# A change to a kernel

A Trainium2 kernel in raw Bass. Each change is traced through the code before it is run; then its result is given, and at the end why.

## The inputs

From the reference program:

~~~python
kernel_name = 'mk_flamingo_gated_d2_seqx_r8_1ddd31'
~~~

The reference program's inputs, by name, type and shape:

~~~text
x: float32 [8, 256, 256]
ctx_2048: float32 [8, 64, 256]
mask_1xSxS2_ff0: float32 [1, 256, 64]
g_xattn: float32 [2]
g_ffn: float32 [2]
L0_xattn_Wq: float32 [256, 2048]
L0_xattn_bq: float32 [2048]
L0_xattn_Wk: float32 [256, 512]
L0_xattn_bk: float32 [512]
L0_xattn_Wv: float32 [256, 512]
L0_xattn_bv: float32 [512]
L0_xattn_Wo: float32 [2048, 256]
L0_xattn_qn_w: float32 [128]
L0_xattn_kn_w: float32 [128]
L0_ffn_wq: float32 [256, 2048]
L0_ffn_bq: float32 [2048]
L0_ffn_wk: float32 [256, 2048]
L0_ffn_bk: float32 [2048]
L0_ffn_wv: float32 [256, 2048]
L0_ffn_bv: float32 [2048]
L0_ffn_wo: float32 [2048, 256]
L0_ffn_bo: float32 [256]
L0_ffn_ln1_w: float32 [256]
L0_ffn_ln1_b: float32 [256]
L0_ffn_ln2_w: float32 [256]
L0_ffn_ln2_b: float32 [256]
L0_ffn_w_gate: float32 [256, 4]
L0_ffn_we1: float32 [4, 256, 256]
L0_ffn_be1: float32 [4, 256]
L0_ffn_we2: float32 [4, 256, 256]
L0_ffn_be2: float32 [4, 256]
L1_xattn_wq: float32 [256, 2048]
L1_xattn_wk: float32 [256, 512]
L1_xattn_wv: float32 [256, 512]
L1_xattn_wo: float32 [2048, 256]
L1_xattn_wk_ctx: float32 [256, 512]
L1_xattn_wv_ctx: float32 [256, 512]
L1_xattn_q_norm_w: float32 [128]
L1_xattn_k_norm_w: float32 [128]
L1_ffn_gate_w: float32 [704, 256]
L1_ffn_up_w: float32 [704, 256]
L1_ffn_down_w: float32 [256, 704]
L1_ffn_gate_s: float32 [704]
L1_ffn_up_s: float32 [704]
L1_ffn_down_s: float32 [256]
~~~

## The kernel

This version passes the check below. Parts that the changes do not touch are left out, as marked.

~~~python
from collections import namedtuple
from contextlib import ExitStack
import numpy as np
import concourse.bass as bass
from concourse import mybir
F32 = mybir.dt.float32
F32R = mybir.dt.float32r
ALU = mybir.AluOpType
ACT = mybir.ActivationFunctionType
AX = mybir.AxisListType
P = 128
B, S, D = 8, 256, 256
SC = 64
T = S // P
KD = D // P
HD = 128
NH, NKV = 16, 4
G = 4
HG = NH // G
GW = HG * HD
E = 4
NI = G * B
# ... lines 23 to 31 left out
def pos(n):
    return max(n, 0) if isinstance(n, int) else n
# ... lines 34 to 40 left out
def build(nc, d, out, spill, stop=99):
    ctx = ExitStack()
    with ctx:
# ... lines 44 to 53 left out
        def sb(name, shape, dt=F32, where=ctx):
            return where.enter_context(nc.sbuf_tensor(name, shape, dt))
# ... lines 56 to 120 left out
        def layer_norm(name, double=False, affine=None, after=None):
# ... lines 122 to 217 left out
            def act(e):
                def body(i, s, _):
                    e.wait_ge(s_tr, i + 1)
                    if affine is None:
                        e.activation(XTh[:, :, columns(i)], pT[:, s, :].rearrange("p (k n) -> p k n", k=KD),
                                     ACT.Copy).then_inc(s_hi, 1)
                    else:
# ... lines 225 to 231 left out
                        e.activation(XTh[:, :, columns(i)], xa[:, s], ACT.Copy).then_inc(s_hi, 1)
# ... lines 233 to 239 left out
        def context(name, scope, wk, wv, KT, w_col, bk=None, VT=None, bv=None, VC=None, first_stream=None):
# ... lines 241 to 286 left out
            def dve(e):
                for c in range(NC):
# ... lines 289 to 300 left out
                    e.tensor_tensor(v, v, bc(ss[:, s, :], 2, HD), ALU.mult).then_inc(s_kn, 1)
                phase_end(e, name)
            def pool(e):
                for c in range(NC):
# ... lines 305 to 307 left out
                    e.tensor_tensor(sq[:, s, :], kb[:, s, :], kb[:, s, :], ALU.mult).then_inc(s_sq, 1)
                    e.wait_ge(s_ss, c + 1)
                    e.tensor_scalar(ss[:, s, :], ss[:, s, :], 1.0 / HD, 1e-6, ALU.mult, ALU.add).then_inc(s_p, 1)
# ... lines 311 to 317 left out
            def act(e):
# ... lines 319 to 329 left out
                for c in range(NC):
                    e.wait_ge(s_t, c + 1)
                    e.activation(KT[:, :, c * P:(c + 1) * P],
                                 pT[:, c % 2, :].rearrange("p (h n) -> p h n", h=NKV),
                                 ACT.Copy, scale=w_col[:, 0:1]).then_inc(s_te, 1)
# ... lines 335 to 354 left out
        def cross_attention_0():
# ... lines 356 to 370 left out
            def pre_dve(e):
                e.wait_ge(s_c, 80)
                e.tensor_tensor(wcol[:, 2:3], wcol[:, 0:1], wcol[:, 1:2], ALU.mult).then_inc(s_w, 1)
# ... lines 374 to 405 left out
            def pool(e):
                def vs(i):
# ... lines 408 to 412 left out
                    e.tensor_tensor(VSl[:, :], src, VSh[:, :].bitcast(F32), ALU.subtract).then_inc(q["vs"], 1)
                def norms(i, s):
                    e.wait_ge(q["sq"], T * i + T)
                    e.wait_ge(q["s1"], pos(i - 1))
                    e.tensor_scalar(rq[:, s], ssq[:, :, :], HD * 1e-6, None, ALU.add).then_inc(q["rqa"], 1)
# ... lines 418 to 436 left out
            def pe(e):
# ... lines 438 to 446 left out
                def vw(i, hp):
                    e.wait_ge(q["vs"], i // 2 + 1)
# ... lines 449 to 454 left out
                def q_tr(i, s):
                    for t in range(T):
                        e.wait_ge(q["qb"], T * i + t + 1)
                        e.wait_ge(q["te"], pos(T * (i - 1) + t + 1))
                        for h in range(HG):
                            ins = e.transpose(pT[:, t, h * P:(h + 1) * P], qb[:, s, t, h * HD:(h + 1) * HD],
                                              ident[:, :])
                        ins.then_inc(q["tr"], 1)
                def scores(i):
                    e.wait_ge(q["te"], T * i + T)
                    e.wait_ge(q["s1"], i)
                    g, b = i // 8, i % 8
                    for t in range(T):
                        for h in range(HG):
                            c = (t * HG + h) * SC
                            ins = e.matmul(pS[:, 0, c:c + SC], qT[:, h, t * P:(t + 1) * P],
                                           KT[:, ds(g), ds(b * SC, SC)], start=True, stop=True)
                    ins.then_inc(q["sc"], 1)
                def p_tr(i):
                    e.wait_ge(q["pn"], i + 1)
                    e.wait_ge(q["pte"], i)
                    for hp in range(2):
                        for t in range(T):
                            c = (hp * T + t) * P
                            ins = e.transpose(pS[:, 1, c:c + P],
                                              PB[:, t, 2 * hp:2 * hp + 2, :].rearrange("p h k -> p (h k)"),
                                              ident[:, :])
                    ins.then_inc(q["pt"], 1)
# ... lines 483 to 517 left out
            def act(e):
                def q_ev(i, t):
                    e.wait_ge(q["tr"], T * i + t + 1)
                    e.wait_ge(q["sc"], i)
                    e.activation(qT[:, :, t * P:(t + 1) * P],
                                 pT[:, t, :].rearrange("p (h n) -> p h n", h=HG), ACT.Copy
                                 ).then_inc(q["te"], 1)
                def squares(i, s, t):
# ... lines 526 to 528 left out
                    for h in range(HG):
                        x = slice(h * HD, (h + 1) * HD)
                        ins = e.activation(sq[:, t, x], qb[:, s, t, x], ACT.Square, accum_out=ssq[:, t, h:h + 1])
                    ins.then_inc(q["sq"], 1)
                def exp(i):
                    e.wait_ge(q["s3"], i + 1)
                    e.activation(PB[:, :, :, :], PB[:, :, :, :], ACT.Exp).then_inc(q["ex"], 1)
                def vw_ev(i, hp):
                    e.wait_ge(q["vw"], i + hp + 1)
                    e.wait_ge(q["f"], i)
                    for r in range(2):
                        for par in range(2):
                            ins = e.activation(VW[par * SC:(par + 1) * SC, r, hp, :],
                                               pO[r * SC:(r + 1) * SC, par * D:(par + 1) * D], ACT.Copy)
                    ins.then_inc(q["vwe"], 1)
                def body(i, s, nxt):
                    first, last = i == 0, i == NI - 1
# ... lines 546 to 558 left out
                    exp(i)
# ... lines 560 to 562 left out
                    if not (i >= NI - 2):
# ... lines 564 to 568 left out
                    e.activation(PT[:, :, :], pS[:, 1, :].rearrange("p (a n) -> p a n", a=2), ACT.Copy
                                 ).then_inc(q["pte"], 1)
                    if not (i >= NI - 2):
                        squares(i + 2, s, 1)
                in_order(e, NI, body, 24)
                phase_end(e, name)
            def dve(e):
# ... lines 576 to 581 left out
                def softmax(i, s, two_more):
# ... lines 583 to 585 left out
                    e.tensor_tensor(PB[:, :, :, :].rearrange("p t h k -> p (t h) k"),
                                    pS[:, 0, :].rearrange("p (a k) -> p a k", k=SC),
                                    bc(rq[:, s].rearrange("p t h -> p (t h)"), 2, SC), ALU.mult
# ... lines 589 to 596 left out
                    e.tensor_tensor(PB[:, :, :, :], PB[:, :, :, :], bc(mx[:, :, :], 3, SC), ALU.subtract
# ... lines 598 to 605 left out
                    e.tensor_tensor(PB[:, :, :, :], PB[:, :, :, :], bc(sm[:, :, :], 3, SC), ALU.mult
                                    ).then_inc(q["pn"], 1)
                def add_out(i):
# ... lines 609 to 611 left out
                    e.scalar_tensor_tensor(r, pF[:, :].rearrange("p (t n) -> p t n", t=T), tanhg[:, 0:1], r,
                                           ALU.mult, ALU.add).then_inc(q["acc"], 1)
                def body(i, s, nxt):
                    first, last = i == 0, i == NI - 1
# ... lines 616 to 619 left out
                    two_more = not (i >= NI - 2)
# ... lines 621 to 627 left out
                in_order(e, NI, body, 24)
# ... lines 629 to 633 left out
        def self_attention(name, scope, w_here, cw_here, w_next, cw_next):
# ... lines 635 to 638 left out
            cosT = sb(name + "_cos", [P, T, HD], F32, scope)
            sinT = sb(name + "_sin", [P, T, HD], F32, scope)
# ... lines 641 to 658 left out
            names = ("raw0", "raw1", "hi", "split", "proj", "taken", "rot", "rotb", "rope", "tr", "te", "sc",
                     "sct", "ex", "rs", "pn", "pv", "oth", "ot", "f", "acc", "const", "bias0", "bias1",
# ... lines 661 to 666 left out
            def at_p(i, h):
                return NT + PER * i + (h if i == NI - 1 else (0, 1, 4, 7)[h])
# ... lines 669 to 673 left out
            def sp(e):
# ... lines 675 to 684 left out
                for i in range(NI):
# ... lines 686 to 696 left out
            def pe(e):
                def proj(i, n):
# ... lines 699 to 704 left out
                    for k in range(KD):
                        cc = slice(w0 + k * GW, w0 + (k + 1) * GW)
# ... lines 707 to 709 left out
                def qk_tr(i, n):
# ... lines 711 to 714 left out
                    for h in range(HG):
                        ins = e.transpose(pT[:, c % 2, h * P:(h + 1) * P],
                                          x[:, n // 2, h * HD:(h + 1) * HD], ident[:, :])
                    ins.then_inc(q["tr"], 1)
                def scores(i, h):
                    e.wait_ge(q["te"], at_qk(i, NT - 1) + 1)
                    e.wait_ge(q["sct"], pos(HG * i + h - 1))
                    for t in range(T):
                        ins = e.matmul(pS[:, h % 2, OFF[t]:OFF[t] + WID[t]], qT[:, h, t * P:(t + 1) * P],
                                       kT[:, h, 0:WID[t]], start=True, stop=True)
                    ins.then_inc(q["sc"], 1)
                def p_tr(i, h):
                    c = at_p(i, h)
                    e.wait_ge(q["pn"], HG * i + h + 1)
                    e.wait_ge(q["te"], pos(c - 1))
                    for j in range(3):
                        ins = e.transpose(pT[:, c % 2, j * P:(j + 1) * P], PB[:, h, j * P:(j + 1) * P],
                                          ident[:, :])
                    ins.then_inc(q["tr"], 1)
                def attend(i, h):
                    e.wait_ge(q["te"], at_p(i, h) + 1)
                    e.wait_ge(q["ot"], HG * i + h)
                    if h == 0:
                        e.wait_ge(q["taken"], NQ * i + NQ)
                    v = slice(h * HD, (h + 1) * HD)
                    e.matmul(pO[:, 0:S], V[:, i % 2, 0, v], PT[:, h % 2, 0:S], start=True, stop=False)
                    e.matmul(pO[:, P:S], V[:, i % 2, 1, v], PT[:, h % 2, S:S + P], start=False, stop=True
                             ).then_inc(q["pv"], 1)
                def out_proj(i, t):
# ... lines 744 to 747 left out
                    r = slice(t * P, (t + 1) * P)
                    for h in range(HG):
                        cc = slice(WO + h * D, WO + (h + 1) * D)
# ... lines 751 to 759 left out
                scores(0, 0)
                proj(1, 1)
                scores(0, 1)
                proj(1, 2)
                proj(1, 3)
                for i in range(NI):
                    j, k = i + 1, i + 2
                    one, two = j < NI, k < NI
                    p_tr(i, 0)
                    scores(i, 2)
                    if one:
                        proj(j, 4)
                    attend(i, 0)
                    if one:
                        proj(j, 5)
                    p_tr(i, 1)
                    scores(i, 3)
                    if one:
# ... lines 778 to 781 left out
                    attend(i, 1)
                    if i:
                        out_proj(i - 1, 1)
                    p_tr(i, 2)
                    if one:
                        qk_tr(j, 2)
                        qk_tr(j, 3)
                    if two:
                        proj(k, 0)
                    attend(i, 2)
                    if one:
                        scores(j, 0)
                    if two:
                        proj(k, 1)
                    p_tr(i, 3)
                    if one:
                        scores(j, 1)
                    if two:
                        proj(k, 2)
                    attend(i, 3)
                    if two:
                        proj(k, 3)
                for t in range(T):
                    out_proj(NI - 1, t)
                phase_end(e, name)
            def act(e):
                def qk_ev(i, n):
# ... lines 809 to 811 left out
                    e.activation((kT if n % 2 else qT)[:, :, (n // 2) * P:(n // 2 + 1) * P],
                                 pT[:, c % 2, :].rearrange("p (h n) -> p h n", h=HG), ACT.Copy
                                 ).then_inc(q["te"], 1)
                def p_ev(i, h):
                    c = at_p(i, h)
                    e.wait_ge(q["tr"], c + 1)
                    e.wait_ge(q["pv"], pos(HG * i + h - 1))
                    e.activation(PT[:, h % 2, :], pT[:, c % 2, 0:SW], ACT.Copy).then_inc(q["te"], 1)
                def exp(i, h):
                    e.wait_ge(q["sct"], HG * i + h + 1)
                    for t in range(T):
                        x = PB[:, h, OFF[t]:OFF[t] + WID[t]]
                        ins = e.activation(x, x, ACT.Exp, scale=-1.0, bias=nm[:, h, t:t + 1],
                                           accum_out=sm[:, h, t:t + 1])
                    ins.then_inc(q["ex"], 1)
                def normalise(i, h):
                    e.wait_ge(q["rs"], HG * i + h + 1)
                    for t in range(T):
                        x = PB[:, h, OFF[t]:OFF[t] + WID[t]]
                        ins = e.activation(x, x, ACT.Copy, scale=rs[:, h, t:t + 1])
                    ins.then_inc(q["pn"], 1)
                def o_ev(i, h):
                    e.wait_ge(q["pv"], HG * i + h + 1)
                    e.wait_ge(q["f"], pos(i - 1))
                    e.activation(OTh[:, i % 2, h, :], pO[:, 0:S], ACT.Copy).then_inc(q["oth"], 1)
                def w_high(i):
                    g = i // 8
                    e.wait_ge(q["proj"], NQ * 8 * g)
                    e.wait_ge(q["f"], pos(i - 1))
                    high_w(e, raw_in, q["hi"], cw_next if g == G - 1 else cw_here, i, i % 2, (g + 1) % 2)
                for n in range(NT):
                    qk_ev(0, n)
                exp(0, 0)
                normalise(0, 0)
                exp(0, 1)
                for i in range(NI):
                    j = i + 1
                    one = j < NI
                    p_ev(i, 0)
                    normalise(i, 1)
                    exp(i, 2)
                    o_ev(i, 0)
                    p_ev(i, 1)
                    normalise(i, 2)
                    if one:
                        qk_ev(j, 0)
                        qk_ev(j, 1)
                    exp(i, 3)
                    o_ev(i, 1)
                    p_ev(i, 2)
                    if one:
                        qk_ev(j, 2)
                        qk_ev(j, 3)
                    normalise(i, 3)
                    o_ev(i, 2)
                    w_high(i)
                    p_ev(i, 3)
                    if one:
                        exp(j, 0)
                        normalise(j, 0)
                        exp(j, 1)
                    o_ev(i, 3)
                phase_end(e, name)
            def dve(e):
                e.wait_ge(q["const"], 48)
                def rotated_bias(n):
                    b = bqk[:, n % 2, :]
                    e.tensor_tensor(heads(RB[:, 0, n, :]), heads(b), table(cosT, n // 2), ALU.mult)
                    e.tensor_tensor(heads(tb[:, n % 2, :]), heads(b, True), table(sinT, n // 2), ALU.mult
# ... lines 881 to 884 left out
                def take(i, n):
                    e.wait_ge(q["proj"], NQ * i + n + 1)
                    if n < 4:
# ... lines 888 to 890 left out
                        e.tensor_tensor(heads(t2[:, n % 2, :]), heads(pA[:, n % 2, :], True),
                                        table(sinT, n // 2), ALU.mult).then_inc(q["rot"], 1)
                        if i:
                            e.wait_ge(q["tr"], at_qk(i - 1, n) + 1)
                        e.tensor_tensor(heads(x), heads(pA[:, n % 2, :]), table(cosT, n // 2), ALU.mult
                                        ).then_inc(q["taken"], 1)
                    else:
                        g = i // 8
                        e.wait_ge(bias_in[g % 2], 16 * (g // 2 + 1))
                        e.wait_ge(q["pv"], pos(HG * (i - 1)))
                        e.tensor_tensor(V[:, i % 2, n - 4, :], pA[:, n % 2, :], bv[:, g % 2, :], ALU.add
                                        ).then_inc(q["taken"], 1)
                def soft(i, h):
                    e.wait_ge(q["sc"], HG * i + h + 1)
                    if i:
                        e.wait_ge(q["tr"], at_p(i - 1, h) + 1)
                    for t in range(T):
                        x = slice(OFF[t], OFF[t] + WID[t])
                        ins = e.tensor_tensor_reduce(PB[:, h, x], pS[:, h % 2, x], mask[:, x],
                                                     -float(HD) ** -0.5, 1e38, ALU.add, ALU.min,
                                                     nm[:, h, t:t + 1])
                    ins.then_inc(q["sct"], 1)
                def recip(i, h):
                    e.wait_ge(q["ex"], HG * i + h + 1)
                    e.wait_ge(q["pn"], pos(HG * (i - 1) + h + 1))
                    e.reciprocal(rs[:, h, :], sm[:, h, :]).then_inc(q["rs"], 1)
                def o_low(i, h):
                    e.wait_ge(q["oth"], HG * i + h + 1)
                    e.tensor_tensor(OTl[:, i % 2, h, :], pO[:, 0:S], OTh[:, i % 2, h, :].bitcast(F32),
                                    ALU.subtract).then_inc(q["ot"], 1)
# ... lines 921 to 932 left out
                soft(0, 0)
                take(1, 1)
                recip(0, 0)
                soft(0, 1)
                take(1, 2)
                recip(0, 1)
                for i in range(NI):
                    j, k = i + 1, i + 2
                    one, two = j < NI, k < NI
                    if one:
                        take(j, 3)
                    soft(i, 2)
                    if one:
                        take(j, 4)
                    recip(i, 2)
                    o_low(i, 0)
                    if one:
                        take(j, 5)
                    soft(i, 3)
                    recip(i, 3)
                    o_low(i, 1)
                    if i:
                        add_out(i - 1)
                    if two:
                        take(k, 0)
                    o_low(i, 2)
                    if one:
                        soft(j, 0)
                    if two:
                        take(k, 1)
                    if one:
                        recip(j, 0)
                        soft(j, 1)
                    if two:
                        take(k, 2)
                    o_low(i, 3)
                    if one:
                        recip(j, 1)
                add_out(NI - 1)
                phase_end(e, name)
            def pool(e):
                e.wait_ge(q["const"], 48)
                made = 0
                def rotated_bias(g, n):
# ... lines 977 to 983 left out
                    e.tensor_tensor(heads(x), heads(b), table(cosT, n // 2), ALU.mult)
                    e.tensor_tensor(heads(tmp), heads(b, True), table(sinT, n // 2), ALU.mult
# ... lines 986 to 1013 left out
                for i in range(NI):
# ... lines 1015 to 1018 left out
                    if i + 2 < NI:
# ... lines 1020 to 1024 left out
        def cross_attention_1(scope, KT, VC, w_here, cw_here, w_next, cw_next):
            name = "x1"
            NU, NT = 3, 3
            OFF, WID = (0, SC + P), (SC + P, SC + S)
            WKV, WO = KD * GW, KD * (GW + 2 * HD)
            PER = NT + HG
            cosT = sb(name + "_cos", [P, T, HD], F32, scope)
            sinT = sb(name + "_sin", [P, T, HD], F32, scope)
            cosk = sb(name + "_cosk", [P, T, HD], F32, scope)
            sink = sb(name + "_sink", [P, T, HD], F32, scope)
            wrow = sb(name + "_w", [P, 4, HD], F32, scope)
            mask = sb(name + "_mask", [P, 4 * P], F32, scope)
            t2 = sb(name + "_t2", [P, T, GW], F32, scope)
            QR = sb(name + "_QR", [P, T, GW], F32, scope)
            KR = sb(name + "_KR", [P, 2, T, HD], F32, scope)
            tk = sb(name + "_tk", [P, 2, T, HD], F32, scope)
            sk = sb(name + "_sk", [P, T, HD], F32, scope)
            ssq = sb(name + "_ssq", [P, T, HG], F32, scope)
            nrq = sb(name + "_nrq", [P, 2, T, HG], F32, scope)
            ssk = sb(name + "_ssk", [P, T], F32, scope)
            qT = sb(name + "_qT", [P, HG, S], F32, scope)
# ... lines 1046 to 1051 stand in the diff
            rs = sb(name + "_rs", [P, HG, T], F32, scope)
            PT = sb(name + "_PT", [P, 2, 4 * P], F32, scope)
            OTh = sb(name + "_OTh", [P, 2, HG, S], F32R, scope)
            OTl = sb(name + "_OTl", [P, 2, HG, S], F32R, scope)
            names = ("raw0", "raw1", "hi", "split", "proj", "kv", "tk", "tq", "rot", "rka", "rk", "rope", "rqa",
                     "rqb", "rq", "tr", "te", "sc", "sct", "ex", "rs", "pn", "pv", "oth", "ot", "f", "acc",
                     "const", "table", "vz", "vs")
            q = {x: sem(f"{name}_{x}") for x in names}
# ... lines 1060 to 1062 left out
            def at_p(i, h):
                return NT + PER * i + (h if i == NI - 1 else (0, 1, 4, 6)[h])
# ... lines 1065 to 1072 left out
            def sp(e):
# ... lines 1074 to 1078 left out
                for i in range(NI):
# ... lines 1080 to 1084 left out
            def pe(e):
                def proj_kv(i):
                    g = i // 8
                    if g:
                        e.wait_ge(q["split"], 8 * (g - 1) + 5)
                    e.wait_ge(q["tq"], pos(T * (i - 1) + 1))
                    for t in range(T):
                        for k in range(KD):
                            cc = slice(WKV + k * 2 * HD, WKV + (k + 1) * 2 * HD)
                            ins = three(e, pA[:, NU * i % 2, t * 2 * HD:(t + 1) * 2 * HD], x_part(XTh, i, k, t),
                                        x_part(XTl, i, k, t), Wh[(g + 1) % 2][:, cc], Wl[(g + 1) % 2][:, cc],
                                        k == 0, k == KD - 1)
                    ins.then_inc(q["proj"], 1)
                def proj_q(i, t):
# ... lines 1099 to 1105 left out
                    for k in range(KD):
                        cc = slice(k * GW, (k + 1) * GW)
# ... lines 1108 to 1110 left out
                def q_tr(i, t):
                    c = at_qk(i, t)
                    e.wait_ge(q["te"], pos(c - 1))
                    e.wait_ge(q["rope"], NT * i + 2 + t)
                    for h in range(HG):
                        ins = e.transpose(pT[:, c % 2, h * P:(h + 1) * P], QR[:, t, h * HD:(h + 1) * HD],
                                          ident[:, :])
                    ins.then_inc(q["tr"], 1)
                def k_tr(i):
                    c = at_qk(i, 2)
                    e.wait_ge(q["te"], pos(c - 1))
                    e.wait_ge(q["rope"], NT * i + 1)
                    for t in range(T):
                        ins = e.transpose(pT[:, c % 2, (1 - t) * P:(2 - t) * P], KR[:, i % 2, t, :], ident[:, :])
                    ins.then_inc(q["tr"], 1)
                def scores(i, h):
                    e.wait_ge(q["te"], at_qk(i, 2) + 1)
                    e.wait_ge(q["sct"], pos(HG * i + h - 1))
                    e.matmul(pS[:, h % 2, 0:SC + P], qT[:, h, 0:P], kT[:, i % 2, SC + P:2 * SC + S],
                             start=True, stop=True)
                    e.matmul(pS[:, h % 2, SC + P:2 * SC + P + S], qT[:, h, P:S], kT[:, i % 2, 0:SC + S],
                             start=True, stop=True).then_inc(q["sc"], 1)
                def p_tr(i, h):
                    c = at_p(i, h)
                    e.wait_ge(q["pn"], HG * i + h + 1)
                    e.wait_ge(q["te"], pos(c - 1))
                    for j, b in enumerate((1, 0, 3, 2)):
                        ins = e.transpose(pT[:, c % 2, j * P:(j + 1) * P], PB[:, h, b * P:(b + 1) * P],
                                          ident[:, :])
                    ins.then_inc(q["tr"], 1)
                def attend(i, h):
                    e.wait_ge(q["te"], at_p(i, h) + 1)
                    e.wait_ge(q["ot"], HG * i + h)
                    if h == 0:
                        e.wait_ge(q["kv"], i + 1)
                        e.wait_ge(q["vs"], i + 1)
                    e.matmul(pO[:, 0:S], V[:, i % 3, 0, :], PT[:, h % 2, P:P + S], start=True, stop=False)
                    e.matmul(pO[:, P:S], V[:, i % 3, 1, :], PT[:, h % 2, P + S:2 * P + S], start=False, stop=False)
                    for t in range(T):
                        ins = e.matmul(pO[:, t * P:(t + 1) * P], VS[:, i % 2, t, :], PT[:, h % 2, 0:P],
                                       start=False, stop=(t == 1))
                    ins.then_inc(q["pv"], 1)
                def out_proj(i, t):
# ... lines 1154 to 1157 left out
                    r = slice(t * P, (t + 1) * P)
                    for h in range(HG):
                        cc = slice(WO + h * D, WO + (h + 1) * D)
                        ins = three(e, pF[:, t * D:(t + 1) * D], OTh[:, i % 2, h, r], OTl[:, i % 2, h, r],
                                    Wh[(g + 1) % 2][:, cc], Wl[(g + 1) % 2][:, cc], h == 0, h == HG - 1)
                    if t == T - 1:
                        ins.then_inc(q["f"], 1)
                proj_kv(0)
                proj_q(0, 0)
                proj_q(0, 1)
                proj_kv(1)
# ... lines 1169 to 1204 stand in the diff
                    if two:
                        proj_q(k, 1)
                    attend(i, 3)
                for t in range(T):
                    out_proj(NI - 1, t)
                phase_end(e, name)
            def act(e):
                def take_kv(i):
                    e.wait_ge(q["proj"], NU * i + 1)
                    e.wait_ge(q["pv"], pos(HG * (i - 2)))
                    x = pA[:, NU * i % 2, :].rearrange("p (t a n) -> p t a n", t=T, a=2)
                    for t in range(T):
                        e.activation(sk[:, t, :], x[:, t, 0, :], ACT.Square, accum_out=ssk[:, t:t + 1])
                    e.activation(V[:, i % 3, :, :], x[:, :, 1, :], ACT.Copy).then_inc(q["kv"], 1)
                def squares(i, t):
                    e.wait_ge(q["rot"], T * i + t + 1)
                    e.wait_ge(q["rqa"], i)
                    for h in range(HG):
# ... lines 1223 to 1235 stand in the diff
                    e.wait_ge(q["sc"], HG * i)
                    e.activation(qT[:, :, t * P:(t + 1) * P], pT[:, c % 2, :].rearrange("p (h n) -> p h n", h=HG),
                                 ACT.Copy).then_inc(q["te"], 1)
                def k_ev(i):
                    c = at_qk(i, 2)
                    e.wait_ge(q["tr"], c + 1)
                    e.wait_ge(q["sc"], pos(HG * (i - 1)))
                    e.activation(kT[:, i % 2, SC:SC + S], pT[:, c % 2, 0:S], ACT.Copy).then_inc(q["te"], 1)
                def p_ev(i, h):
                    c = at_p(i, h)
                    e.wait_ge(q["tr"], c + 1)
                    e.wait_ge(q["pv"], pos(HG * i + h - 1))
                    e.activation(PT[:, h % 2, :], pT[:, c % 2, :], ACT.Copy).then_inc(q["te"], 1)
                def exp(i, h):
                    e.wait_ge(q["sct"], HG * i + h + 1)
                    for t in range(T):
                        x = PB[:, h, OFF[t]:OFF[t] + WID[t]]
                        ins = e.activation(x, x, ACT.Exp, scale=-1.0, bias=nm[:, h, t:t + 1],
                                           accum_out=sm[:, h, t:t + 1])
                    ins.then_inc(q["ex"], 1)
                def normalise(i, h):
                    e.wait_ge(q["rs"], HG * i + h + 1)
                    for t in range(T):
                        x = PB[:, h, OFF[t]:OFF[t] + WID[t]]
                        ins = e.activation(x, x, ACT.Copy, scale=rs[:, h, t:t + 1])
                    ins.then_inc(q["pn"], 1)
                def o_ev(i, h):
                    e.wait_ge(q["pv"], HG * i + h + 1)
                    e.wait_ge(q["f"], pos(i - 1))
                    e.activation(OTh[:, i % 2, h, :], pO[:, 0:S], ACT.Copy).then_inc(q["oth"], 1)
                def w_high(i):
                    g = i // 8
# ... lines 1268 to 1284 stand in the diff
                for i in range(NI):
                    j, k = i + 1, i + 2
                    one, two = j < NI, k < NI
# ... lines 1288 to 1293 stand in the diff
                    if one:
# ... lines 1295 to 1320 stand in the diff
                for j, (o, a, w) in enumerate(((cosk, cosT, 2), (sink, sinT, 3), (cosT, cosT, 0),
                                               (sinT, sinT, 1))):
                    e.tensor_tensor(o[:, :, :], a[:, :, :], bc(wrow[:, w, :], 1, T), ALU.mult
                                    ).then_inc(q["table"], 1)
                    e.wait_ge(q["table"], j + 1)
                def take_q(i, t):
                    b = pA[:, (NU * i + 1 + t) % 2, :]
# ... lines 1328 to 1330 left out
                    e.tensor_tensor(heads(t2[:, t, :]), heads(b, True), table(sinT, t), ALU.mult)
                    if i:
                        e.wait_ge(q["tr"], at_qk(i - 1, t) + 1)
                    e.tensor_tensor(heads(QR[:, t, :]), heads(b), table(cosT, t), ALU.mult).then_inc(q["rot"], 1)
                def rotate_k(i):
                    e.wait_ge(q["rk"], i + 1)
                    if i >= 2:
                        e.wait_ge(q["tr"], at_qk(i - 2, 2) + 1)
                    x = pA[:, NU * i % 2, :].rearrange("p (t a n) -> p t a n", t=T, a=2)
                    for t in range(T):
                        r = ssk[:, t:t + 1]
                        e.scalar_tensor_tensor(halves(KR[:, i % 2, t, :]), halves(x[:, t, 0, :]), r,
                                               halves(cosk[:, t, :]), ALU.mult, ALU.mult)
                        ins = e.scalar_tensor_tensor(halves(tk[:, i % 2, t, :]), halves(x[:, t, 0, :], True), r,
                                                     halves(sink[:, t, :]), ALU.mult, ALU.mult)
                    ins.then_inc(q["tk"], 1)
                def soft(i, h):
# ... lines 1348 to 1352 left out
                    for t in range(T):
                        x = slice(OFF[t], OFF[t] + WID[t])
# ... lines 1355 to 1358 left out
                def recip(i, h):
                    e.wait_ge(q["ex"], HG * i + h + 1)
                    e.wait_ge(q["pn"], pos(HG * (i - 1) + h + 1))
                    e.reciprocal(rs[:, h, :], sm[:, h, :]).then_inc(q["rs"], 1)
                def o_low(i, h):
                    e.wait_ge(q["oth"], HG * i + h + 1)
                    e.tensor_tensor(OTl[:, i % 2, h, :], pO[:, 0:S], OTh[:, i % 2, h, :].bitcast(F32),
                                    ALU.subtract).then_inc(q["ot"], 1)
                def add_out(i):
                    e.wait_ge(q["f"], i + 1)
                    e.wait_ge(q["acc"], i)
                    r = R[:, T * (i % 8):T * (i % 8) + T, :]
                    e.scalar_tensor_tensor(r, pF[:, :].rearrange("p (t n) -> p t n", t=T), tanhg[:, 2:3], r,
                                           ALU.mult, ALU.add).then_inc(q["acc"], 1)
                rotate_k(0)
# ... lines 1374 to 1381 stand in the diff
                recip(0, 1)
                for i in range(NI):
                    j, k = i + 1, i + 2
                    one, two = j < NI, k < NI
# ... lines 1386 to 1413 stand in the diff
                    e.tensor_copy(kT[:, i % 2, :].rearrange("p (a n) -> p a n", n=SC)[:, ::5, :],
                                  bc(KT[:, g, b * SC:(b + 1) * SC], 1, 2))
                def inverse_norm_k(i):
                    e.wait_ge(q["kv"], i + 1)
                    e.tensor_scalar(ssk[:, :], ssk[:, :], 1.0 / HD, 1e-6, ALU.mult, ALU.add).then_inc(q["rka"], 1)
                    e.wait_ge(q["rka"], i + 1)
                    e.tensor_tensor(ssk[:, :], ssk[:, :], mhalf[:, 0:T], ALU.pow).then_inc(q["rk"], 1)
# ... lines 1421 to 1424 left out
                def sum_q(i, t):
                    e.wait_ge(q["rot"], T * i + t + 1)
                    e.tensor_tensor(QR[:, t, :], QR[:, t, :], t2[:, t, :], ALU.add).then_inc(q["rope"], 1)
                def inverse_norms_q(i):
# ... lines 1429 to 1431 left out
                    e.tensor_scalar(a, ssq[:, :, :].rearrange("p t h -> p (t h)"), HD * 1e-6, None, ALU.add
# ... lines 1433 to 1436 left out
                    e.tensor_scalar(a, a, -1.0, None, ALU.mult).then_inc(q["rq"], 1)
                def w_low(i):
                    g = i // 8
                    low_w(e, q["hi"], q["split"], cw_next if g == G - 1 else cw_here, i, i % 2, g % 2)
                for i in range(2):
                    context_keys(i)
                    inverse_norm_k(i)
                    sum_k(i)
# ... lines 1445 to 1459 stand in the diff
            close_phase(name)
            return Phase(sp, pool, act, dve, pe)
        if stop >= 2:
            lnp = sb("lnp", [P, 4, KD])
            s_lnp, s_sp = sem("s_lnp"), sem("s_spill")
            sc_bo = ExitStack()
            bo = sb("bo", [P, D], F32, sc_bo)
# ... lines 1467 to 1479 left out
        def experts(scope):
# ... lines 1481 to 1522 left out
            def pe(e):
# ... lines 1524 to 1533 left out
                def up(i, s, x):
                    c = E * i + x
                    e.wait_ge(q["ge"], pos(c - 1))
                    for m in range(NM):
                        for k in range(KD):
                            w = slice((x * KD + k) * D + m * P, (x * KD + k) * D + (m + 1) * P)
# ... lines 1540 to 1545 left out
                def down(i, x):
# ... lines 1547 to 1549 left out
                    for t in range(T):
                        r = slice(t * P, (t + 1) * P)
                        for k in range(NM):
                            w = slice(W2 + (x * NM + k) * D, W2 + (x * NM + k + 1) * D)
# ... lines 1554 to 1596 left out
            def dve(e):
# ... lines 1598 to 1601 left out
                def gates(i):
# ... lines 1603 to 1613 left out
                    step(i, 5, e.tensor_tensor(lg[:, :, :], lg[:, :, :], sm[:, :, :].to_broadcast([P, T, E]),
                                               ALU.mult))
# ... lines 1616 to 1621 left out
                    for t in range(T):
                        ins = e.tensor_tensor(eq[:, t], eq[:, t], before[:, :, :], ALU.mult)
# ... lines 1624 to 1634 left out
                    step(i, 8, e.tensor_tensor(tmp[:, :, :], is1[:, :, :], lg[:, :, :], ALU.mult))
# ... lines 1636 to 1642 left out
                    step(i, 12, e.tensor_tensor(w2[:, :, :], v2[:, :, :], w1[:, :, :], ALU.mult))
                    e.tensor_tensor(is0[:, :, :], is0[:, :, :], w1[:, :, :].to_broadcast([P, T, E]), ALU.mult)
                    step(i, 13, e.tensor_tensor(is1[:, :, :], is1[:, :, :], w2[:, :, :].to_broadcast([P, T, E]),
                                                ALU.mult))
# ... lines 1647 to 1652 left out
                def combine(i, s, x):
# ... lines 1654 to 1656 left out
                    for t in range(T):
                        r = R[:, ds(T * i + t), :].rearrange("p a n -> p (a n)")
                        ins = e.scalar_tensor_tensor(r, pS[:, x % 2, t * D:(t + 1) * D], comb[:, t, x:x + 1],
                                                     r, ALU.mult, ALU.add)
                    ins.then_inc(q["dt"], 1)
                    e.wait_ge(q["dt"], c + 1)
                def body(i, s, _):
# ... lines 1664 to 1671 left out
                    e.scalar_tensor_tensor(r, r, tanhg[:, 1:2], xsp[:, s], ALU.mult, ALU.add
# ... lines 1673 to 1677 left out
            def pool(e):
# ... lines 1679 to 1684 left out
                def biases(i, x):
# ... lines 1686 to 1688 left out
                    for t in range(T):
                        ins = e.tensor_scalar(tb[:, t, :], be2[:, x, :], comb[:, t, x:x + 1], None, ALU.mult)
# ... lines 1691 to 1709 left out
        if stop >= 4:
            x1 = ExitStack()
            KT1 = sb("x1_KT", [P, NKV, B * SC], F32, x1)
            VC1 = sb("x1_VC", [P, B, NKV * HD], F32, x1)
            kn = sb("x1_kn", [P, 1], F32, x1)
            s_kn = sem("x1_kn")
            with ExitStack() as tmp:
                context1 = context("c1", tmp, d["x1_Wk"], d["x1_Wv"], KT1, kn, VC=VC1)
# ... lines 1718 to 1720 left out
        def feed_forward(scope):
# ... lines 1722 to 1743 left out
            def pe(e):
                def up(i, s, m):
                    c = FM * i + m
                    e.wait_ge(q["h"], pos(c - 1))
                    for j, at in ((0, 0), (1, WU)):
                        o = pA[:, m % 2, j * S:(j + 1) * S]
                        for k in range(KD):
                            w = slice(at + k * FW + m * P, at + k * FW + (m + 1) * P)
# ... lines 1752 to 1756 left out
                def down(i, s):
                    e.wait_ge(q["hl"], FM * i + FM)
                    e.wait_ge(q["y"], i)
                    for t in range(T):
                        r = slice(t * P, (t + 1) * P)
                        for k in range(FM):
                            w = slice(WD + k * D, WD + (k + 1) * D)
# ... lines 1764 to 1784 left out
            def dve(e):
                e.wait_ge(q["const"], 48)
                e.tensor_scalar(dsc[:, :], dsc[:, :], tanhg[:, 3:4], None, ALU.mult).then_inc(q["ds"], 1)
                e.wait_ge(q["ds"], 1)
                def result(i):
                    e.wait_ge(q["f"], i + 1)
                    e.wait_ge(q["acc"], i)
                    e.tensor_tensor(y[:, :, :], pF[:, :].rearrange("p (t n) -> p t n", t=T),
                                    bc(dsc[:, :], 1, T), ALU.mult).then_inc(q["y"], 1)
                def body(i, s, _):
                    for m in range(FM):
# ... lines 1796 to 1798 left out
                        e.scalar_tensor_tensor(HDf[:, m % 2, :], pA[:, m % 2, S:2 * S], us[:, m:m + 1],
                                               act_g[:, m % 2, :], ALU.mult, ALU.mult).then_inc(q["h"], 1)
# ... lines 1801 to 1944 left out
def layout(v):
# ... lines 1946 to 1957 left out
    o = {"x": a["x"], "ctxT": c(a["ctx_2048"].reshape(B * SC, D).T), "mask": a["mask_1xSxS2_ff0"]}
# ... lines 1959 to 1973 left out
    inv = (1.0 / np.float32(10000.0) ** (np.arange(0, HD, 2, dtype=np.float32) / np.float32(HD))).astype(np.float32)
# ... lines 1975 to 1986 left out
    earlier = np.tril(np.ones((E, E), np.float32), -1)
# ... lines 1988 to 2020 left out
~~~

## The check

Each version is built for the chip and then run in the instruction-level simulator with its race detector on. The run must end, and the outputs must be finite and agree with the reference within bounds. A version can fail by a data race, a semaphore race, a deadlock, NaN or inf, wrong values, a read of memory that it has not written, or a refusal by the build. The simulator fills memory that was never written with NaN and refuses most reads of bytes that still belong to an earlier tile. The race detector takes semaphore waits and drains, with what follows from them, as order. Queue order serves between TensorE's matmuls and transposes, except in the row-tile case below; on another engine it does not order a compute instruction's write after an earlier compute instruction's read, whatever the distance. It also counts as data races, when nothing orders them, two engines on one PSUM bank and 32-partition quadrant, reads included; two matmuls from different row tiles of one tiling mode into one bank and quadrant; and two Pool instructions in which different Q7 cores both read or both write the same 16 partitions, the cores being counted from each operand's start partition. A wait on an engine's compute instruction covers its earlier compute instructions. Most reads of SBUF or PSUM bytes last written under another tensor's name are refused, padding included.

## Change 1, to the kernel above

~~~diff
--- before.py
+++ after.py
@@ -1046,6 +1046,7 @@
             kT = sb(name + "_kT", [P, 2, 2 * SC + S], F32, scope)
             V = sb(name + "_V", [P, 3, T, HD], F32, scope)
             VS = sb(name + "_VS", [P, 2, T, HD], F32, scope)
+            half = sb(name + "_half", [P, T], F32, scope)
             PB = sb(name + "_P", [P, HG, 4 * P], F32, scope)
             nm = sb(name + "_nm", [P, HG, T], F32, scope)
             sm = sb(name + "_sm", [P, HG, T], F32, scope)
@@ -1169,36 +1170,36 @@
                 q_tr(0, 0)
                 q_tr(0, 1)
                 k_tr(0)
+                scores(0, 0)
                 proj_q(1, 0)
-                scores(0, 0)
+                scores(0, 1)
                 proj_q(1, 1)
-                scores(0, 1)
                 for i in range(NI):
                     j, k = i + 1, i + 2
                     one, two = j < NI, k < NI
                     p_tr(i, 0)
                     scores(i, 2)
+                    if two:
+                        proj_kv(k)
+                    attend(i, 0)
+                    p_tr(i, 1)
+                    scores(i, 3)
+                    if one:
+                        q_tr(j, 0)
+                        q_tr(j, 1)
                     if i:
                         out_proj(i - 1, 0)
-                    attend(i, 0)
+                    attend(i, 1)
+                    p_tr(i, 2)
+                    if one:
+                        k_tr(j)
                     if i:
                         out_proj(i - 1, 1)
-                    p_tr(i, 1)
-                    scores(i, 3)
-                    if one:
-                        q_tr(j, 0)
-                        q_tr(j, 1)
-                    if two:
-                        proj_kv(k)
-                    attend(i, 1)
-                    p_tr(i, 2)
-                    if one:
-                        k_tr(j)
+                    attend(i, 2)
+                    if one:
+                        scores(j, 0)
                     if two:
                         proj_q(k, 0)
-                    attend(i, 2)
-                    if one:
-                        scores(j, 0)
                     p_tr(i, 3)
                     if one:
                         scores(j, 1)
@@ -1223,13 +1224,6 @@
                         x = pA[:, (NU * i + 1 + t) % 2, h * HD:(h + 1) * HD]
                         ins = e.activation(x, x, ACT.Square, accum_out=ssq[:, t, h:h + 1])
                     ins.then_inc(q["tq"], 1)
-                def context_values(i):
-                    e.wait_ge(q["pv"], pos(HG * (i - 1)))
-                    for t in range(T):
-                        k = slice(t * SC, (t + 1) * SC)
-                        g = i // 8
-                        ins = e.activation(VS[k, i % 2, t, :], VC[k, i % 8, g * HD:(g + 1) * HD], ACT.Copy)
-                    ins.then_inc(q["vs"], 1)
                 def q_ev(i, t):
                     c = at_qk(i, t)
                     e.wait_ge(q["tr"], c + 1)
@@ -1268,17 +1262,15 @@
                     e.wait_ge(q["proj"], NU * 8 * g)
                     e.wait_ge(q["f"], pos(i - 1))
                     high_w(e, raw_in, q["hi"], cw_next if g == G - 1 else cw_here, i, i % 2, g % 2)
-                e.wait_ge(q["vz"], 1)
                 take_kv(0)
                 squares(0, 0)
                 squares(0, 1)
                 take_kv(1)
-                context_values(0)
                 q_ev(0, 0)
                 q_ev(0, 1)
                 k_ev(0)
+                exp(0, 0)
                 squares(1, 0)
-                exp(0, 0)
                 normalise(0, 0)
                 exp(0, 1)
                 squares(1, 1)
@@ -1288,6 +1280,8 @@
                     p_ev(i, 0)
                     normalise(i, 1)
                     exp(i, 2)
+                    if two:
+                        take_kv(k)
                     o_ev(i, 0)
                     p_ev(i, 1)
                     normalise(i, 2)
@@ -1295,26 +1289,25 @@
                         q_ev(j, 0)
                         q_ev(j, 1)
                     exp(i, 3)
-                    if two:
-                        take_kv(k)
                     o_ev(i, 1)
                     p_ev(i, 2)
                     if one:
                         k_ev(j)
                     normalise(i, 3)
+                    o_ev(i, 2)
+                    w_high(i)
+                    if one:
+                        exp(j, 0)
+                    p_ev(i, 3)
+                    if one:
+                        normalise(j, 0)
                     if two:
                         squares(k, 0)
-                    o_ev(i, 2)
-                    w_high(i)
-                    p_ev(i, 3)
-                    if one:
-                        context_values(j)
-                        exp(j, 0)
-                        normalise(j, 0)
+                    if one:
                         exp(j, 1)
+                    o_ev(i, 3)
                     if two:
                         squares(k, 1)
-                    o_ev(i, 3)
                 phase_end(e, name)
             def dve(e):
                 e.wait_ge(q["const"], 64)
@@ -1374,8 +1367,8 @@
                 take_q(0, 0)
                 take_q(0, 1)
                 rotate_k(1)
+                soft(0, 0)
                 take_q(1, 0)
-                soft(0, 0)
                 recip(0, 0)
                 soft(0, 1)
                 take_q(1, 1)
@@ -1386,28 +1379,41 @@
                     soft(i, 2)
                     recip(i, 2)
                     o_low(i, 0)
+                    soft(i, 3)
+                    if two:
+                        rotate_k(k)
+                    recip(i, 3)
+                    o_low(i, 1)
                     if i:
                         add_out(i - 1)
-                    soft(i, 3)
-                    recip(i, 3)
-                    o_low(i, 1)
+                    o_low(i, 2)
+                    if one:
+                        soft(j, 0)
                     if two:
-                        rotate_k(k)
                         take_q(k, 0)
-                    o_low(i, 2)
-                    if one:
-                        soft(j, 0)
+                    if one:
                         recip(j, 0)
                         soft(j, 1)
                     if two:
                         take_q(k, 1)
+                    if one:
+                        recip(j, 1)
                     o_low(i, 3)
-                    if one:
-                        recip(j, 1)
                 add_out(NI - 1)
                 phase_end(e, name)
             def pool(e):
-                e.memset(VS[:, :, :, :], 0.0).then_inc(q["vz"], 1)
+                e.memset(half[:, :], 0.0).then_inc(q["vz"], 1)
+                for t in range(T):
+                    e.wait_ge(q["vz"], t + 1)
+                    e.memset(half[t * SC:(t + 1) * SC, t:t + 1], 1.0).then_inc(q["vz"], 1)
+                e.wait_ge(q["vz"], T + 1)
+                def context_values(i):
+                    g = i // 8
+                    e.wait_ge(q["pv"], pos(HG * (i - 1)))
+                    for t in range(T):
+                        ins = e.tensor_scalar(VS[:, i % 2, t, :], VC[:, i % 8, g * HD:(g + 1) * HD],
+                                              half[:, t:t + 1], None, ALU.mult)
+                    ins.then_inc(q["vs"], 1)
                 def context_keys(i):
                     g, b = i // 8, i % 8
                     e.wait_ge(q["sc"], pos(HG * (i - 1)))
@@ -1445,15 +1451,19 @@
                     sum_q(i, 0)
                     sum_q(i, 1)
                     inverse_norms_q(i)
+                context_values(0)
                 for i in range(NI):
-                    k = i + 2
+                    j, k = i + 1, i + 2
+                    if k < NI:
+                        inverse_norm_k(k)
+                    if j < NI:
+                        context_values(j)
                     if k < NI:
                         context_keys(k)
-                        inverse_norm_k(k)
                         sum_k(k)
-                        sum_q(k, 0)
                     w_low(i)
                     if k < NI:
+                        sum_q(k, 0)
                         sum_q(k, 1)
                         inverse_norms_q(k)
                 phase_end(e, name)
~~~

### Trace

1. The diff, in order.
 - `half` [P, T] F32 is added (8 bytes a partition).
 - PE: `scores(0, 0)` and `scores(0, 1)` move ahead of the `proj_q(1, *)`. In the loop `proj_kv(k)` goes up before `attend(i, 0)`, both `out_proj(i - 1, *)` go down, and `proj_q(k, 0)` goes after `scores(j, 0)` (pA, pF, pS).
 - ACT: `context_values` and the `vz` wait go. `take_kv(k)` goes up, `exp(j, 0)` goes before `p_ev(i, 3)`, and the `squares` move.
 - DVE: `soft(0, 0)`, `rotate_k(k)`, `add_out`, `take_q(k, 0)` and `recip(j, 1)` move.
 - Pool: `half` is memset under `vz`, and `context_values` becomes a `tensor_scalar` into VS. `inverse_norm_k` goes first and `sum_q(k, 0)` after `w_low`.

2. `half`. The first memset covers 128 partitions and gives vz=1. The t=0 memset (partitions 0-63, column 0) waits vz>=1 and gives 2. The t=1 memset (64-127, column 1) waits 2 and gives 3, and `wait_ge(q["vz"], T + 1)` is 3. Partitions 64-79 are written by core 4 at first and by core 0 when the operand starts at 64. The Trainium skill's GPSIMD reference says consecutive Pool instructions are no barrier between cores; each pair here has a semaphore wait. All bytes are written under `half`.

3. VS values. The old code copied VC[0:64] into VS[0:64, t=0] and VC[64:128] into VS[64:128, t=1] over zeros. The new one multiplies all 128 partitions by `half[:, t]`, which is 1 on exactly those rows and 0 elsewhere. Could 0 times an unwritten VC byte give NaN? The removed lines read both halves of VC for every i%8 and g, so the bytes are written and finite. Result equal. The operands are all in SBUF, and the same Pool form, a [P,1] scalar with `None, ALU.mult`, stands in `biases`.

4. VS order. Slot i%2 was last read by attend(i-2, 3), the 4(i-1)th `pv`; the wait is `pos(HG * (i - 1))`. `vs` rises once per call, and attend(i, 0) waits `i + 1`. Calls: 0 before the loop, then j=1..31 in trips 0..30, 32 in all. The reader of VC is now Pool; its writer's closing lines are left out, but Pool already reads KT of the same earlier phase.

5. Transposes. PE order in a trip is p_tr 0, p_tr 1, q_tr, q_tr, p_tr 2, k_tr, p_tr 3. That matches (0, 1, 4, 6), with q at 2, 3 and k at 5. ACT evacuates in the same order, so `te` and `tr` counts keep their meaning.

6. `proj_kv(k)` earlier. Its bank 3k%2 was last used by q(k-1, 0). The wait tq >= 2(k-1)+1 is squares(k-1, 0), itself after `rot`, so both readers are done. For i=0, k=2: tq>=3 is squares(1, 0), in the ACT prologue. For g change, k=8: split>=5 is w_low(4), and PE is in trip 6. No cycle.

7. `take_kv(k)` earlier. V slot k%3 was read by i-1; pv >= 4i covers attend(i-1, 3). Does it overwrite `ssk` while rotate_k(k-1) reads it? proj >= 3k+1 implies tq, which implies rot of take_q(k-1, 0), which DVE issues after rotate_k(k-1). Closed.

8. `t2` and `sum_q(k, 0)` later. Lines 1328-1330 are left out, so is sum_q(k-1, 0) done before take_q(k, 0) rewrites t2? rotate_k(k), earlier on DVE, waits rk >= k+1. Pool raises that in trip i, after the whole of trip i-1, including sum_q(k-1, *). In the prologue rotate_k(1) precedes take_q(1, 0) and its rk=2 follows sum_q(0, *). Rope order remains sum_k, sum_q 0, sum_q 1.

9. Other pA users. proj_q(k, 0) overwrites q(k-1, 1). PE has passed attend(i, 2), whose `te` wait covers p_ev(i, 2), issued on ACT after squares(j, 1). proj_q(k, 1) overwrites kv(k). p_tr(i, 3) before it needs normalise(i, 3), hence recip(i, 3), which DVE now issues after rotate_k(k). In the prologue, proj_q(1, 1) rests on unprinted waits that the old order needed too.

10. kT and context keys. context_keys(k) waits sc >= 4(i+1), so scores(i, 3) has ended; the previous user of slot k%2 is i. sum_k(k) follows it on Pool, k_tr waits that rope, and k_ev and scores follow. Ordered.

11. Deadlock, middle trip.
 - PE: p_tr 0 and scores 2 need trip i-1. proj_kv(k) needs squares(i+1, 0) of trip i-1. attend 0 needs vs i+1, raised in Pool trip i-1.
 - ACT take_kv(k) needs proj_kv(k), already ahead of attend 0; then o_ev(i, 0).
 - DVE: o_low 0, soft 3, then rotate_k(k). That needs Pool's inverse_norm_k(k), first in trip i, and take_kv(k). recip 3 needs exp(i, 3), whose sct is soft 3, earlier.
 - o_low 1 precedes add_out(i-1), which needs out_proj(i-1, 1), issued on PE before attend 2. Then o_low 2 follows o_ev 2.
 - exp(j, 0) needs soft(j, 0), after o_low 2, with scores(j, 0) right after attend 2. p_ev 3 follows, so attend 3 is reachable.
 - normalise(j, 0) needs recip(j, 0), behind take_q(k, 0), behind proj_q(k, 0): all before p_tr 3 on PE.
 - recip(j, 1) needs exp(j, 1), which ACT puts before o_ev 3. No circle.

12. Prologue and end. scores(0, 0) and scores(0, 1) wait sct 0. exp(0, 0), squares(1, 0) and normalise(0, 0) match soft, take_q(1, 0) and recip. context_values(0) follows inverse_norms_q(1), which needs squares(1, 1); nothing in that chain needs attend(0, 0). Trip 31 drops all j and k work, and PE, ACT and DVE stay matched.

13. Later `out_proj`. The f waits in o_ev and w_high are at i-1, raised in trip i-1. For WO at a group change, out_proj(8g-1) runs in trip 8g; for g = 1 and 2, 2560 columns in eight parts put WO from part 4 on, at i=8g+4 with f >= 8g+3. Safe.

14. Weighing: no fault found. The riskiest new access is Pool's write of VS beside TensorE's reads, closed by `e.wait_ge(q["pv"], pos(HG * (i - 1)))` and the `vs` wait. What remains is unprinted waits. The forecast is a pass.

Verdict before the run: it passes the check (chance of passing: 88 in 100).

### Result

The version passed the check. It also gave the right result on a Trainium2 chip.

## Why change 1 passed

A near version failed with a data race:

~~~text
RaceCondition: Serialization hazard (Pool instruction with Q7 core 4 reading SBUF partitions 64-79 then Pool instruction with Q7 core 0 reading SBUF partitions 64-79): the earlier instruction is Pool instruction #771 and engine Pool is only synchronized with Pool instructions through #770 when the current instruction issues; two Q7 cores both reading, or both writing, the same 16 SBUF partitions at the same time can corrupt data and hang the Pool engine (seen on trn2 hardware). Make the Pool engine wait for the earlier instruction's completion before it issues the current one.
Earlier instruction:
[cut]
~~~

From that version to this one:

~~~diff
--- before.py
+++ after.py
@@ -1047,4 +1047,5 @@
             V = sb(name + "_V", [P, 3, T, HD], F32, scope)
             VS = sb(name + "_VS", [P, 2, T, HD], F32, scope)
+            half = sb(name + "_half", [P, T], F32, scope)
             PB = sb(name + "_P", [P, HG, 4 * P], F32, scope)
             nm = sb(name + "_nm", [P, HG, T], F32, scope)
@@ -1402,12 +1403,15 @@
                 phase_end(e, name)
             def pool(e):
-                e.memset(VS[:, :, :, :], 0.0).then_inc(q["vz"], 1)
-                e.wait_ge(q["vz"], 1)
+                e.memset(half[:, :], 0.0).then_inc(q["vz"], 1)
+                for t in range(T):
+                    e.wait_ge(q["vz"], t + 1)
+                    e.memset(half[t * SC:(t + 1) * SC, t:t + 1], 1.0).then_inc(q["vz"], 1)
+                e.wait_ge(q["vz"], T + 1)
                 def context_values(i):
                     g = i // 8
                     e.wait_ge(q["pv"], pos(HG * (i - 1)))
                     for t in range(T):
-                        k = slice(t * SC, (t + 1) * SC)
-                        ins = e.tensor_copy(VS[k, i % 2, t, :], VC[k, i % 8, g * HD:(g + 1) * HD])
+                        ins = e.tensor_scalar(VS[:, i % 2, t, :], VC[:, i % 8, g * HD:(g + 1) * HD],
+                                              half[:, t:t + 1], None, ALU.mult)
                     ins.then_inc(q["vs"], 1)
                 def context_keys(i):
~~~

The easiest break was Pool's own neighbours. In a Pool compute instruction, the cores are counted from the operand's start partition (settled rule). Two unsynchronised Pool instructions whose different cores both read, or both write, the same 16 partitions are a race (message).

The near version's `e.tensor_copy(VS[k, i % 2, t, :], VC[k, ...])` at t=1 starts at 64, so core 0 reads 64-79. A full-width Pool instruction before it reads 64-79 with core 4. `context_values` waits only on `pv`, a TensorE count, which does not cover that neighbour. The message fits: core 4 reading 64-79 in #771, then core 0, with Pool synchronised only through #770. It does not name the pair. The later instruction is the t=1 copy, the only read at 64 in the lines that differ; the earlier is likely a full-width one such as those of `inverse_norms_q(1)`.

Here `VS[:, i % 2, t, :]`, `VC[:, ...]` and `half[:, t:t + 1]` all start at partition 0, so each core keeps its own partitions from one instruction to the next. The zero in `half` replaces the partition slice. The one operand left at 64 in the changed lines is the memset of `half`, which waits `vz` >= 2 before it issues. `e.wait_ge(q["vz"], T + 1)`, which is 3, holds what follows.

The trace in hindsight. The forecast was right. Step 2 came nearest: it saw core 4 against core 0 on 64-79 and closed the memsets by `vz`. Step 3 settled values, but no step said that the `tensor_scalar` starts at 0 beside its Pool neighbours, the point that the near version failed on; step 14 named VS against TensorE instead.

Step 1 is false in "move ahead of the `proj_q(1, *)`": `scores(0, 1)` precedes only `proj_q(1, 1)`, and `proj_q(1, 0)` still comes before it.

Steps 8, 9, 12 and 13 touch left-out lines; the eight weight parts in 13 are inferred, since `high_w` is not printed. The pass settles the reordering doubts for the simulator.

To carry over. When work moves to Pool, check each operand's start partition against the Pool instructions around it: a start at 64 beside a full-width one, where both read or both write the same 16 partitions, needs a completion wait or an explicit drain between, while full-width operands with a 0/1 mask avoid the mismatch.
